# A change to a kernel

A Trainium2 kernel in raw Bass. Each change is traced through the code before it is run; then its result is given, and at the end why.

## The inputs

From the reference program:

~~~python
kernel_name = 'mk_macaron_d1_jaxref_r4_1d248c'
_drawn_inputs = setup_inputs
def setup_inputs(seed: int=0):
    np.random.seed(seed)
    _w = jnp.asarray
    def _L0_attn_setup():
        import jax, jax.numpy as jnp
        import numpy as np
        import math
        B, S, D = (4, 512, 256)
        H = 16
        HD = D // H
        DL = 64
        LAMBDA_DECAY = 0.01
        key = jax.random.key(seed)
        ks = jax.random.split(key, 8)
        sc = lambda fan_in: 1.0 / math.sqrt(fan_in)
        return {'x': jax.random.normal(ks[0], (B, S, D), dtype=jnp.float32), 'W_q': jax.random.normal(ks[1], (D, D), dtype=jnp.float32) * sc(D), 'W_k': jax.random.normal(ks[2], (D, D), dtype=jnp.float32) * sc(D), 'W_v': jax.random.normal(ks[3], (D, D), dtype=jnp.float32) * sc(D), 'W_o': jax.random.normal(ks[4], (D, D), dtype=jnp.float32) * sc(D), 'W_down_kv': jax.random.normal(ks[5], (D, DL), dtype=jnp.float32) * sc(D), 'W_up_k': jax.random.normal(ks[6], (DL, D), dtype=jnp.float32) * sc(DL), 'W_up_v': jax.random.normal(ks[7], (DL, D), dtype=jnp.float32) * sc(DL)}
    _L0_attn_in = _L0_attn_setup()
    def _L0_ffn_setup():
        import jax, jax.numpy as jnp
        import numpy as np
        EMBED = 256
        NUM_EXPERTS = 8
        TOP_K = 2
        key = jax.random.key(seed)
        ks = jax.random.split(key, 6)
        scale = EMBED ** (-0.5)
        return {'x': jax.random.normal(ks[0], (4, 1024, EMBED), jnp.float32), 'router_w': jax.random.normal(ks[1], (EMBED, NUM_EXPERTS), jnp.float32) * scale, 'router_b': jnp.zeros((NUM_EXPERTS,), jnp.float32), 'we_gate': jax.random.normal(ks[2], (NUM_EXPERTS, EMBED, EMBED), jnp.float32) * scale, 'we_up': jax.random.normal(ks[3], (NUM_EXPERTS, EMBED, EMBED), jnp.float32) * scale, 'we_down': jax.random.normal(ks[4], (NUM_EXPERTS, EMBED, EMBED), jnp.float32) * scale}
    _L0_ffn_in = _L0_ffn_setup()
    _d = {'L0_attn_x': _L0_attn_in['x'], 'L0_attn_W_q': _L0_attn_in['W_q'], 'L0_attn_W_k': _L0_attn_in['W_k'], 'L0_attn_W_v': _L0_attn_in['W_v'], 'L0_attn_W_o': _L0_attn_in['W_o'], 'L0_attn_W_down_kv': _L0_attn_in['W_down_kv'], 'L0_attn_W_up_k': _L0_attn_in['W_up_k'], 'L0_attn_W_up_v': _L0_attn_in['W_up_v'], 'L0_ffn_router_w': _L0_ffn_in['router_w'], 'L0_ffn_router_b': _L0_ffn_in['router_b'], 'L0_ffn_we_gate': _L0_ffn_in['we_gate'], 'L0_ffn_we_up': _L0_ffn_in['we_up'], 'L0_ffn_we_down': _L0_ffn_in['we_down']}
    _x0 = _d['L0_attn_x']
    _d['L0_attn_x'] = jax.random.normal(jax.random.fold_in(jax.random.key(seed), 1), (16, 1024, 256), dtype=_x0.dtype)
    del _x0
    return _d
def setup_inputs(seed=0):
    import zlib
    import numpy as np
    out = dict(_drawn_inputs(seed))
    spreads = {'L0_ffn_router_b': (0.0, 0.1)}
    factors = {}
    for name, (base, spread) in spreads.items():
        noise = np.random.default_rng([zlib.crc32(name.encode()), seed]).standard_normal(out[name].shape)
        drawn = base * np.exp(spread * noise) if base else spread * noise
        out[name] = jnp.asarray(drawn.astype(out[name].dtype))
    for name, factor in factors.items():
        out[name] = (out[name] * factor).astype(out[name].dtype)
    return out
~~~

## The kernel

This version passes the check below. Parts that the changes do not touch are left out, as marked.

~~~python
import concourse.bass as bass
from concourse import mybir
from contextlib import ExitStack
import numpy as np
F32 = mybir.dt.float32
BF16 = mybir.dt.bfloat16
F32R = mybir.dt.float32r
I32 = mybir.dt.int32
U32 = mybir.dt.uint32
ACT = mybir.ActivationFunctionType
ALU = mybir.AluOpType
AX = mybir.AxisListType
D = 256
# ... lines 14 to 17 left out
E = 8
B = 16
# ... lines 20 to 22 left out
NBLK = 272
# ... lines 24 to 27 left out
        self.engine, self.met = engine, {}
    def wait_ge(self, sem, n):
        if n > self.met.get(id(sem), 0):
            self.met[id(sem)] = n
            self.engine.wait_ge(sem, n)
class Signal:
    def __init__(self, sem, base):
        self.sem, self.base = sem, base
    def at(self, n):
        return self.sem, (self.base + n if n > 0 else 0)
class Signals:
    def __init__(self, nc, ctx):
        self.nc, self.ctx, self.sems, self.value = nc, ctx, {}, {}
    def new(self, name, total):
        if name not in self.sems:
            self.sems[name] = self.ctx.enter_context(self.nc.semaphore(name))
            self.value[name] = 0
        s = Signal(self.sems[name], self.value[name])
        self.value[name] += total
        return s
# ... lines 48 to 53 left out
        self.sem, self.n = sem, 0
    def end(self, instruction):
        instruction.then_inc(self.sem, 1)
        self.n += 1
        return self.sem, self.n
def fence(w, ends):
    for sem, n in ends:
# ... lines 61 to 73 left out
            self.P, self.EX, self.M = sb("P", [128, NT, 2]), sb("EX", [128, NT, 2]), sb("M", [128, NT, 2])
            self.first, self.fin = sb("first", [128, self.NR]), sb("fin", [128, self.NR])
class Moe:
    XB, Z, NX, NYB, CBF = 8, 4, 8, 6, 3
    def __init__(self, nc, sig, NT, xin, out, xs, ys, cst, w, begin, tag, tables=None, routes=None):
        self.nc, self.NT, self.NG, self.begin, self.xs, self.ys = nc, NT, NT // 4, begin, xs, ys
        self.cst, self.wt, self.tables, self.routed = cst, w, tables, routes is not None
# ... lines 81 to 105 left out
            self.P, self.EX, self.M = sb("P", [128, NT, 2]), sb("EX", [128, NT, 2]), sb("M", [128, NT, 2])
# ... lines 107 to 124 left out
        self.loaded = sig.new("m_loaded", 16 * (3 if self.routed else 8))
# ... lines 126 to 139 left out
        self.rows, self.gate_diff, self.gate_exp, self.gates = (
            sig.new("m_" + n, 1) for n in ("rows", "gate_diff", "gate_exp", "gates"))
# ... lines 142 to 156 left out
    def route_memory(self, sb):
        NT, Z, XB = self.NT, self.Z, self.XB
        self.xT = sb("xT", [128, Z, 2, 512])
        self.st, self.mv = sb("st", [128, Z, 4, 6]), sb("mv", [128, Z, 4, 2])
        self.ve, self.sq, self.rs = sb("ve", [128, Z, 4]), sb("sq", [128, Z, 4]), sb("rs", [128, Z, 4])
# ... lines 162 to 182 left out
    def sync(self, e, w):
        XB, NG, NX, NYB, NB = self.XB, self.NG, self.NX, self.NYB, self.NB
        fence(w, self.begin)
        for dst, src in ((self.ident[:], self.cst["ident"]), (self.misc[:], self.cst["misc"]), (self.jf[:], self.cst["jf"])):
            e.dma_start(dst, src).then_inc(self.loaded.sem, 16)
        def load(g):
            w.wait_ge(*self.scattered[g % XB].at(128 * (g // XB)))
            e.dma_start(self.X[:, g % XB], self.xv[g]).then_inc(self.x_in[g % XB].sem, 16)
# ... lines 191 to 196 left out
        else:
            for dst, src in ((self.trif[:], self.cst["tri"]), (self.rw[:], self.wt["rw"].rearrange("(k p) n -> p k n", p=128)),
                             (self.rb[:], self.wt["rb"].rearrange("(o n) -> o n", o=1).to_broadcast([128, E]))):
                e.dma_start(dst, src).then_inc(self.loaded.sem, 16)
# ... lines 201 to 211 left out
        for x in range(self.NR):
            r = e.value_load(self.padi[0:1, x:x + 1], min_val=0, max_val=self.NR * self.CAP - 128)
            e.dma_start(self.xs[bass.ds(r, 128), :], self.zero[:]).then_inc(self.padded.sem, 16)
# ... lines 215 to 222 left out
        def xload(j):
            w.wait_ge(*self.xg_turned.at(j - NX + 1))
            r = e.value_load(self.tabR[0:1, j:j + 1], min_val=0, max_val=self.NR * self.CB - 1)
            e.dma_start(self.xg[:, j % NX], self.xs[bass.ds(r * 128, 128), :]).then_inc(self.xg_in[j % NX].sem, 16)
        def combine(groups, q):
            fetch, _add, store = self.stage(groups, q)
            for g in store:
                w.wait_ge(*self.added.at(g + 1))
# ... lines 231 to 236 left out
        for j in range(NB + 2):
            if j >= 2:
                w.wait_ge(*self.y_taken.at(j - 1))
                e.dma_start(self.ys[128 * (j - 2):128 * (j - 1), :], self.yb[:, (j - 2) % NYB]).then_inc(self.y_out[(j - 2) % NYB].sem, 16)
            if j == 4 and self.tables:
                w.wait_ge(*self.rows.at(1))
                e.dma_start(self.tables[0], self.yi[:]).then_inc(self.loaded.sem, 16)
                w.wait_ge(*self.gates.at(1))
                e.dma_start(self.tables[1], self.G[:]).then_inc(self.loaded.sem, 16)
# ... lines 246 to 255 left out
    def tensor(self, e, w, bank):
        NG, NB, Z = self.NG, self.NB, self.Z
        fence(w, self.begin)
        w.wait_ge(*self.loaded.at(48 if self.routed else 96))
        for g in range(0 if self.routed else NG + 4):
            if 0 <= (i := g - 2) < NG:
                z, xb = i % Z, i % self.XB
                w.wait_ge(*self.normed.at(i + 1))
# ... lines 264 to 332 left out
    def scalar(self, e, w, bank):
# ... lines 334 to 360 left out
        for j in range(NB + 2):
# ... lines 362 to 370 left out
            if j >= 2:
# ... lines 372 to 374 left out
                e.activation(self.yb[:, i % self.NYB], bank[6 + i % 2][:, 0:D], ACT.Copy).then_inc(self.y_taken.sem, 1)
    def vector(self, e, w, bank, own):
# ... lines 377 to 381 left out
        w.wait_ge(*self.loaded.at(48 if self.routed else 96))
# ... lines 383 to 389 left out
        for g in range(0 if self.routed else NG + 4):
            if 0 <= (i := g - 4) < NG:
# ... lines 392 to 397 left out
                e.tensor_tensor(base[:, 1 - zb], base[:, zb], rkb[:, 32:40], ALU.add).then_inc(self.rk_taken.sem, 1)
# ... lines 399 to 412 left out
                e.tensor_copy(self.idx[:, xb], self.P[:, 4 * i:4 * i + 4, :]).then_inc(self.placed.sem, 1)
            if 0 <= (i := g - 3) < NG:
                z = i % Z
                w.wait_ge(*self.logits.at(i + 1))
                e.tensor_tensor(self.lg[:, z], bank[4 + i % 2][:, 0:32].rearrange("p (t e) -> p t e", t=4),
                                self.rb[:].rearrange("p (o e) -> p o e", o=1).to_broadcast([128, 4, E]), ALU.add).then_inc(self.lg_taken.sem, 1)
# ... lines 419 to 433 left out
                e.tensor_tensor(self.O[:, z], self.OH[:, z, :, 0, :], self.OH[:, z, :, 1, :], ALU.add).then_inc(self.picked.sem, 1)
            if 0 <= (i := g - 1) < NG:
                z, xb = i % Z, i % self.XB
                sq, rs, ve = self.sq[:, z, :], self.rs[:, z, :], self.ve[:, z, :]
# ... lines 438 to 451 left out
                ins.then_inc(self.normed.sem, 1)
            if g < NG:
                z, xb = g % Z, g % self.XB
                w.wait_ge(*self.x_in[xb].at(16 * (g // self.XB + 1)))
# ... lines 456 to 461 left out
                e.tensor_scalar_add(self.ve[:, z, :], self.mv[:, z, :, 1], EPS).then_inc(self.var.sem, 1)
# ... lines 463 to 509 left out
        def split_x(j):
            w.wait_ge(*self.xg_hi.at(j + 1))
            w.wait_ge(*self.gu_done.at(j - 2))
            e.tensor_tensor(self.xgT[:, j % 3, 1], bank[j % 2][:, 0:256], self.xgT[:, j % 3, 0].bitcast(F32), ALU.subtract).then_inc(self.xg_lo.sem, 1)
        def add(groups, q):
            for g in self.stage(groups, q)[1]:
                z = g % self.CBF
                w.wait_ge(*self.xc_in[z].at(16 * (g // self.CBF + 1)))
                w.wait_ge(*self.y_in[z].at(128 * (g // self.CBF + 1)))
# ... lines 519 to 524 left out
                ins.then_inc(self.added.sem, 1)
        split_x(0)
        split_x(1)
        for j in range(NB + 2):
            if j < NB:
                w.wait_ge(*self.silu.at(j + 1))
                w.wait_ge(*self.h_turned.at(j - 1))
                e.tensor_tensor(self.hb[:, j % 2], self.sg[:, j % 2], bank[2 + j % 2][:, 256:512], ALU.mult).then_inc(self.h_done.sem, 1)
            if j == 4:
                self.results(e, w, own)
            if 1 <= j < NB + 1:
# ... lines 536 to 540 left out
                e.tensor_tensor(self.hT[:, i % 2, 1], bank[4 + i % 2][:, 0:256], self.hT[:, i % 2, 0].bitcast(F32), ALU.subtract).then_inc(self.h_split.sem, 1)
# ... lines 542 to 551 left out
    def split_weight(self, e, w, i):
        dst = self.shares[i][1]
        w.wait_ge(*self.w_hi.at(i + 1))
        e.tensor_tensor(dst[1], self.wst[:, i % 4], dst[0].bitcast(F32), ALU.subtract).then_inc(self.w_lo.sem, 1)
    def results(self, e, w, own):
        P, T1, G = self.P, self.T1, self.G
# ... lines 558 to 565 left out
        e.tensor_copy(self.yi[:], P[:]).then_inc(self.rows.sem, 1)
        e.tensor_tensor(G[:, :, 1], self.M[:, :, 1], self.M[:, :, 0], ALU.subtract).then_inc(self.gate_diff.sem, 1)
# ... lines 568 to 572 left out
        e.tensor_tensor(G[:, :, 1], G[:, :, 1], G[:, :, 0], ALU.mult).then_inc(self.gates.sem, 1)
    def gpsimd(self, e, w):
# ... lines 575 to 583 left out
        def gather(groups, q, blocks):
            for g in self.stage(groups, q)[0]:
# ... lines 586 to 588 left out
                w.wait_ge(*self.rows.at(1))
                w.wait_ge(*self.added.at(g - self.CBF + 1))
                for t in range(4):
                    for k in range(2):
                        e.indirect_dma_start(
                            self.Y[:, z, 2 * t + k, :], None, self.ys[0:128 * blocks, :],
                            bass.IndirectOffsetOnAxis(ap=self.yi[:, 4 * g + t, k:k + 1], axis=0)).then_inc(self.y_in[z].sem, 16)
# ... lines 596 to 604 left out
class Attention:
    NS, NP, LEAD, DIAG = 3, 4, 4, 7
    ORDER = (0, 1, 2, 3, 7, 4, 5, 6)
    def __init__(self, nc, sig, x0, ys, tables, x1, x2, parts, mdram, xs, routes, cst, w, begin):
        self.xs, self.routes = xs, routes
        self.nc, self.x0, self.ys, self.tables, self.x1, self.x2 = nc, x0, ys, tables, x1, x2
# ... lines 611 to 617 left out
        self.P, self.Sd = sb("P", [128, NP, S]), sb("Sd", [128, 4, 8, 128])
        self.V = sb("V", [128, 2, 8, H, 17])
        self.XR, self.xT, self.lat = sb("XR", [128, 8, D]), sb("xT", [128, 2, S]), sb("lat", [DL, S])
        self.qs = sb("qs", [128, 2, 2, 512])
        self.pt = sb("pt", [128, 2, 3, 2, 512], BF16)
# ... lines 623 to 628 left out
        self.wq, self.wk, self.wo = sb("wq", [128, 2, D]), sb("wk", [128, 2, D]), sb("wo", [128, 2, D])
        self.wd, self.wuk, self.wuv = sb("wd", [128, 2, DL]), sb("wuk", [DL, D]), sb("wuv", [DL, D])
# ... lines 631 to 633 left out
        self.st, self.mv = sb("st", [128, 6]), sb("mv", [128, 8, 2])
        self.ve, self.sq, self.rs, self.half = sb("ve", [128, 8]), sb("sq", [128, 8]), sb("rs", [128, 8]), sb("half", [128, 8])
# ... lines 636 to 638 left out
        self.RX, self.rxT = sb("RX", [128, 2, 2, D]), sb("rxT", [128, 2, 256])
# ... lines 640 to 642 left out
        self.rst, self.rmv = sb("rst", [128, 2, 6]), sb("rmv", [128, 2, 2])
        self.rve, self.rsq, self.rrs = sb("rve", [128, 2]), sb("rsq", [128, 2]), sb("rrs", [128, 2])
        self.lg, self.m8, self.i8 = sb("lg", [128, 2, E]), sb("m8", [128, 2, 8]), sb("i8", [128, 2, 8], U32)
        self.OH, self.O = sb("OH", [128, 2, 2, E]), sb("O", [128, 2, E], BF16)
# ... lines 647 to 657 stand in the diff
        self.res_in, self.res_out = sig.ring("a_res_in", [32 * B] * 2), sig.ring("a_res_out", [32 * B] * 2)
        self.ones_set, self.v_ones, self.v_zero = (sig.new("a_" + n, 1) for n in ("ones_set", "v_ones", "v_zero"))
        self.w_ready = sig.new("a_w_ready", 2)
        self.added, self.var, self.normed = (sig.new("a_" + n, B * k) for n, k in (("added", 2), ("var", 1), ("normed", 1)))
        self.part_hi, self.part_lo = (sig.new("a_" + n, 16 * B) for n in ("part_hi", "part_lo"))
        self.filled, self.taken = sig.new("a_filled", len(self.unit)), sig.new("a_taken", len(self.unit))
        self.s_filled, self.s_read = sig.new("a_s_filled", 34 * NPAIR + 20 * B), sig.new("a_s_read", 34 * NPAIR + 20 * B)
        self.shifted = sig.new("a_shifted", 2 * NPAIR)
        self.m_max = sig.new("a_m_max", NPAIR)
        self.weighed, self.ou_copied = sig.new("a_weighed", 8 * NPAIR), sig.new("a_ou_copied", NPAIR)
        self.spread = sig.new("a_spread", B)
        self.r_consts = sig.new("a_r_consts", 1)
        self.r_var, self.r_normed, self.r_logits, self.r_picked = (sig.new("a_r_" + n, 4 * B) for n in ("var", "normed", "logits", "picked"))
        self.r_scattered = sig.ring("a_r_scattered", [64 * 2 * B] * 2)
    def order(self):
        NPAIR, LEAD = self.NPAIR, self.LEAD
        yield from (("weight", 0), ("weight", 1), ("weight", 2))
        yield from (i for i in self.gather_order(0) if i)
        gather, units = [(b, self.gather_order(b)) for b in range(1, B)], [(b, self.unit_order(b)) for b in range(B)]
        begun, late, outs, route, after, split = set(), [], [], [], [], None
# ... lines 678 to 683 left out
        def routing():
            for unit in list(route):
                for item in unit[1]:
                    if item is None:
                        break
                    yield item
                else:
                    route.remove(unit)
        for item in units[0][1]:
# ... lines 693 to 698 stand in the diff
        for s in range(-8 - LEAD, 8 * NPAIR + 2):
            p, kb = divmod(s, 8)
            if kb == 0 and 2 <= p + 2 < NPAIR:
                while units and units[0][0] <= (p + 2) // 8 and (p + 2 >= 4 or units[0][0]):
                    while gather and gather[0][0] <= units[0][0]:
                        yield from advance(gather)
                    yield from advance(units)
# ... lines 706 to 717 left out
            if after and after[0][0] <= s:
                split = after.pop(0)[1]
                yield from (("mturn", split), ("sub", 2 * split))
# ... lines 721 to 732 left out
            yield from routing()
            for _ in range(2 if s < 48 else 1):
                if gather and gather[0][0] - 1 in begun:
                    yield from advance(gather)
# ... lines 737 to 743 stand in the diff
                yield ("W", wp, wk)
                if wk == 7:
                    late.append((wp, self.norm_order(wp)))
        for _p, items in late:
            for item in items:
                if item:
                    yield item
                    outs.append((B - 1, self.out_order(B - 1)))
        for _b, items in outs:
            for item in items:
                if item is None:
                    yield from routing()
# ... lines 756 to 759 left out
        while route:
            yield from routing()
    def gather_order(self, b):
        if b == 0:
            yield ("load", 0)
        for half in range(2):
# ... lines 766 to 768 left out
            for k in range(2):
                yield from (("add", b, half, k), None)
        yield ("keep", b)
        yield None
        for t in range(8):
            yield from (("stats", b, t), None)
        yield from (("var", b), None, ("newton", b), None)
        for t in range(8):
            yield ("center", b, t)
# ... lines 778 to 780 left out
        for ch in range(2):
            yield from (("turn", b, ch), None)
        if b + 1 < B:
            yield ("load", b + 1)
    def unit_order(self, b):
        for ch in range(2):
# ... lines 787 to 800 stand in the diff
        for t2 in range(4):
            yield ("res", b, t2)
            if t2 % 2 == 0:
                yield from (None, ("oturn", b, t2 // 2), None)
            yield from (None, ("out", b, t2), None, ("store", b, t2), None, None, None, None)
    def route_order(self, b, t2):
        for kind, n in (("r_stats", 1), ("r_newton", 1), ("r_center", 2), ("r_turn", 3), ("r_logits", 2), ("r_pick", 2), ("r_rank", 3), ("r_place", 2)):
            yield from (*[None] * n, (kind, b, t2))
    def number(self):
        self.unit, self.s_unit, z = {}, {}, 0
        for item in self.plan:
            if item[0] in ("project", "mturn", "norm", "out", "r_logits", "r_rank"):
# ... lines 813 to 816 left out
                self.s_unit["scores", *item[1]] = z - 1
            if item[0] in ("weight", "turn", "latent", "values", "oturn", "r_turn"):
                self.unit[item] = len(self.unit)
            if item[0] == "step" and item[2]:
# ... lines 821 to 826 stand in the diff
        return self.taken.at(self.unit[item] + 1)
    def m_parts(self, p):
        return self.s_taken("mturn", p)
    def s_full(self, *item):
        return self.s_filled.at(self.s_unit[item] + 1)
# ... lines 832 to 854 left out
        return out
    def sync(self, e, w):
        NS, wt, cst = self.NS, self.w, self.cst
# ... lines 858 to 863 stand in the diff
                         (self.wuv[:], wt["upv"]), (self.wo[:], fold(wt["o"])),
                         (self.trif[:], cst["tri"]), (self.misc[:], cst["misc"]), (self.rw[:], fold(wt["rw"])),
                         (self.rb[:], wt["rb"].rearrange("(o n) -> o n", o=1).to_broadcast([128, E]))):
            e.dma_start(dst, src).then_inc(self.loaded.sem, 16)
        for kind, *at in self.plan:
            if kind == "load":
                b = at[0]
# ... lines 871 to 886 stand in the diff
                w.wait_ge(*self.part_lo.at(2 * (8 * b + i) + 2))
                for c in range(3):
                    for v in range(2):
                        dst = self.parts[b % 2, of, 8 * hf:8 * hf + 8, c, :, v, 512 * ch:512 * ch + 512]
                        e.dma_start(dst, self.pt[:, i % 2, c, v, :]).then_inc(self.parts_out[i % 2].sem, 16)
            if kind == "stack":
                p = at[0]
# ... lines 894 to 900 stand in the diff
                qd, kd = self.qst[:, 2 * s:2 * s + 2], self.kst[:, 2 * s:2 * s + 2]
                for c, (r0, r1) in enumerate(((0, 3), (3, 5), (5, 6))):
                    for r in range(r0, r1):
# ... lines 904 to 915 left out
            if kind == "res":
                b, t2 = at
                w.wait_ge(*self.x1_out.at(16 * (b + 1)))
# ... lines 919 to 921 left out
                            self.x1[b, 256 * t2:256 * t2 + 256].rearrange("(t p) d -> p t d", p=128)).then_inc(self.res_in[t2 % 2].sem, 16)
            if kind == "store":
                b, t2 = at
# ... lines 925 to 930 stand in the diff
        fence(w, self.begin)
        w.wait_ge(*self.loaded.at(240))
        w.wait_ge(*self.w_ready.at(2))
# ... lines 934 to 953 left out
        for item in self.plan:
# ... lines 955 to 971 left out
            if kind == "turn":
                b, ch = at
                w.wait_ge(*self.normed.at(b + 1))
                for k in range(2):
                    for t in range(4):
                        ins = e.transpose(to[:, 512 * k + 128 * t:512 * k + 128 * t + 128], self.XR[:, 4 * ch + t, 128 * k:128 * k + 128], self.ident[:])
                ins.then_inc(self.filled.sem, 1)
            if kind == "latent":
                b, ch = at
                w.wait_ge(*self.result("weight", 2))
                w.wait_ge(*self.result("turn", b, ch))
                for k in range(2):
                    ins = e.matmul(to[0:DL, 0:512], self.wkv[:, k, :], self.xT[:, k, 512 * ch:512 * ch + 512], start=(k == 0), stop=(k == 1))
# ... lines 985 to 996 stand in the diff
                else:
                    w.wait_ge(*self.result("latent", b, ch))
                    ins = e.matmul(of, self.wuk[:, 128 * hf:128 * hf + 128], self.lat[:, sl], start=True, stop=True)
                ins.then_inc(self.s_filled.sem, 1)
            if kind == "values":
# ... lines 1002 to 1029 left out
            if kind == "r_rank":
                b, t2 = at
                of = bank[z % 3]
# ... lines 1033 to 1050 left out
            if kind == "oturn":
                b, ch = at
# ... lines 1053 to 1077 left out
            if kind == "W":
                p, kb = at
                b = p // 8
                w.wait_ge(*self.result("values", b, 3))
# ... lines 1082 to 1091 left out
    def scalar(self, e, w, ps, bank):
# ... lines 1093 to 1095 left out
        for item in self.plan:
            kind, *at = item
            if item in self.unit:
                a = self.unit[item]
                of = slot[a % 2]
                w.wait_ge(*self.filled.at(a + 1))
            if kind == "weight" and at[0] < 2:
                e.activation(self.wT.rearrange("p (j i q) -> p j i q", j=2, i=2)[:, :, at[0], :],
                             of[:, 0:256].rearrange("p (j q) -> p j q", j=2), ACT.Copy).then_inc(self.taken.sem, 1)
            if kind == "weight" and at[0] == 2:
                e.activation(self.wkv[:], of[:, 0:128].rearrange("p (k n) -> p k n", k=2), ACT.Copy).then_inc(self.taken.sem, 1)
            if kind == "turn":
# ... lines 1108 to 1114 stand in the diff
                b, ch = at
                if b:
                    w.wait_ge(*self.full("values", b - 1, 3))
                e.activation(self.lat[:, 512 * ch:512 * ch + 512], of[0:DL, 0:512], ACT.Copy).then_inc(self.taken.sem, 1)
            if kind == "cast":
                b, i, c = at
                j = 8 * b + i
                w.wait_ge(*(self.part_lo.at(2 * j + 1) if c else self.s_taken("project", b, i)))
                w.wait_ge(*self.parts_out[j % 2].at(96 * (j // 2)))
                e.activation(self.pt[:, j % 2, c], self.qs[:, i % 2], ACT.Copy).then_inc(self.part_hi.sem, 1)
            if kind == "values":
# ... lines 1126 to 1128 left out
                e.activation(self.V[:, b % 2, 2 * t2:2 * t2 + 2, :, 0:16], of[:, 0:512].rearrange("p (t h d) -> p t h d", t=2, h=H), ACT.Copy).then_inc(self.taken.sem, 1)
            if kind == "r_turn":
# ... lines 1131 to 1134 left out
                e.activation(self.rxT[:].rearrange("p k t -> p (k t)"), of[:, 0:512], ACT.Copy).then_inc(self.taken.sem, 1)
            if kind == "oturn":
                b, ch = at
                if ch or b:
                    w.wait_ge(*self.s_full("out", b if ch else b - 1, 1 if ch else 3))
                e.activation(self.OF[:], of.rearrange("p (k t) -> p k t", k=2), ACT.Copy).then_inc(self.taken.sem, 1)
            if kind == "step" and at[1]:
                p, kb = at[1]
                for hh in (1, 0):
# ... lines 1144 to 1146 left out
                    e.activation(self.P[:, i % NP, :], slot[a % 2], ACT.Exp).then_inc(self.taken.sem, 1)
            if kind == "W" and at[1] == 7:
                p = at[0]
                w.wait_ge(*self.weighed.at(8 * p + 8))
                w.wait_ge(*(self.s_full("norm", p - 2) if p >= 2 else self.result("weight", 2)))
                e.activation(self.Ou[:, p % 2], bank[3], ACT.Copy).then_inc(self.ou_copied.sem, 1)
    def vector(self, e, w, ps, bank, own):
        XR, ve, mv = self.XR, self.ve, self.mv
# ... lines 1155 to 1158 left out
        w.wait_ge(*self.loaded.at(240))
# ... lines 1160 to 1162 left out
        k = own.end(e.tensor_scalar_mul(first[:], self.misc[:, 0:NR], float(self.routes.CAP)))
        w.wait_ge(*k)
        based = own.end(e.tensor_copy(base[:, 0, :], first[:, 0:E]))
        e.tensor_tensor(self.wk[:], self.wk[:], self.wv, ALU.add).then_inc(self.w_ready.sem, 1)
# ... lines 1167 to 1175 stand in the diff
                w.wait_ge(*k)
                last = own.end(e.bn_aggr(mv[:, t, :], self.st[:]))
            if kind == "var":
                w.wait_ge(*last)
                e.tensor_scalar_add(ve[:], mv[:, :, 1], EPS).then_inc(self.var.sem, 1)
            if kind == "step" and at[0]:
                p, o = at[0]
                for hh in range(2):
                    for u in range(2):
                        of = bank[z % 3].rearrange("p (b k) -> p b k", k=128)
                        z += 1
                        w.wait_ge(*self.s_filled.at(z))
                        if o == self.DIAG:
                            if p >= 2:
                                w.wait_ge(*self.full("T", p - 2, 7, hh))
                            for t in range(4):
                                ins = e.tensor_tensor_reduce(self.Sd[:, (2 * p + hh) % 4, 4 * u + t, :], of[:, t], self.Dm[:], 1.0, LOWEST, ALU.mult, ALU.max,
                                                             accum_out=self.mab[:, 1, 8 * hh + 4 * u + t:8 * hh + 4 * u + t + 1])
                            ins.then_inc(self.s_read.sem, 1)
                        else:
                            w.wait_ge(*self.m_max.at(p - 1))
                            e.tensor_reduce(self.mx[:, p % 2, hh, 8 * o + 4 * u:8 * o + 4 * u + 4], of, op=ALU.max, axis=AX.X).then_inc(self.s_read.sem, 1)
# ... lines 1198 to 1206 left out
            if kind == "mturn":
                p = at[0]
                of, mp = bank[z % 3], self.mp[:, p % 2]
                m, rest = of[0:16, 0:128], of[0:16, 128:256]
# ... lines 1211 to 1219 left out
                e.scalar_tensor_tensor(mp[:, 2], rest, -1.0, mp[:, 1], ALU.mult, ALU.subtract).then_inc(self.s_read.sem, 1)
# ... lines 1221 to 1232 left out
            if kind == "r_logits":
                b, t2 = at
                of = bank[z % 3][:, 0:2 * E].rearrange("p (t e) -> p t e", t=2)
# ... lines 1236 to 1245 left out
            if kind == "r_rank":
                b, t2 = at
                u = 4 * b + t2
                of, rk, pr = bank[z % 3], bank[z % 3][:, 4 * E:6 * E], bank[z % 3][:, 8 * E:12 * E].rearrange("p (t k e) -> p t k e", t=2, k=2)
# ... lines 1250 to 1259 left out
                e.tensor_reduce(self.routes.P[:, 8 * b + 2 * t2:8 * b + 2 * t2 + 2, :], pr, op=ALU.add, axis=AX.X).then_inc(self.s_read.sem, 1)
# ... lines 1261 to 1267 left out
            if kind == "project":
                b, i = at
                of, ch = bank[z % 3], i % 2
                z += 1
                w.wait_ge(*self.s_filled.at(z))
                w.wait_ge(*self.part_lo.at(2 * (8 * b + i - 1)))
# ... lines 1274 to 1276 left out
            if kind == "norm":
                p = at[0]
                b, h = p // 8, 32 * (p % 8)
                of = bank[z % 3]
# ... lines 1281 to 1287 left out
                k = own.end(e.reciprocal(self.rc[:], of.rearrange("p (t c x) -> p t c x", t=4, c=4)[:, :, :, 16]))
                w.wait_ge(*k)
                for qh in range(2):
                    ins = e.tensor_tensor(self.OT[:, b % 2, 4 * qh:4 * qh + 4, h:h + 32].rearrange("p t (h x) -> p t h x", h=2), on[:, :, :, qh, 0:16],
                                          self.rc[:].rearrange("p t (h q) -> p t h q", q=2)[:, :, :, qh:qh + 1].to_broadcast([128, 4, 2, 16]), ALU.mult)
                ins.then_inc(self.s_read.sem, 1)
            if kind == "out":
                b, t2 = at
                u = 4 * b + t2
                of = bank[z % 3]
                z += 1
                w.wait_ge(*self.s_filled.at(z))
                w.wait_ge(*self.res_in[t2 % 2].at(16 * (u // 2 + 1)))
                w.wait_ge(*self.res_out[t2 % 2].at(16 * (u // 2)))
                w.wait_ge(*self.r_normed.at(u - 1))
                e.tensor_tensor(self.ob[:, t2 % 2], of, self.res[:, t2 % 2], ALU.add).then_inc(self.s_read.sem, 1)
# ... lines 1304 to 1325 stand in the diff
                w.wait_ge(*got)
                ins = e.tensor_tensor(x, x, y, ALU.add)
                if k:
                    ins.then_inc(self.added.sem, 1)
                else:
                    w.wait_ge(*own.end(ins))
            if kind == "newton":
                b = at[0]
                rs, sq, ve = self.rs[:], self.sq[:], self.ve[:]
                w.wait_ge(*self.var.at(b + 1))
                k = own.end(e.tensor_tensor(rs, ve, self.half[:], ALU.pow))
                w.wait_ge(*k)
                k = own.end(e.tensor_tensor(sq, rs, rs, ALU.mult))
                w.wait_ge(*k)
                k = own.end(e.tensor_tensor(sq, sq, ve, ALU.mult))
                w.wait_ge(*k)
# ... lines 1342 to 1355 stand in the diff
                e.tensor_tensor(pt[:, j % 2, 2] if c else self.qs[:, i % 2], self.qs[:, i % 2], pt[:, j % 2, c], ALU.subtract).then_inc(self.part_lo.sem, 1)
            if kind == "r_newton":
                b, t2 = at
                u = 4 * b + t2
                rs, sq, ve = self.rrs[:], self.rsq[:], self.rve[:]
                w.wait_ge(*self.r_var.at(u + 1))
                k = own.end(e.tensor_tensor(rs, ve, self.half[:, 0:2], ALU.pow))
                w.wait_ge(*k)
                k = own.end(e.tensor_tensor(sq, rs, rs, ALU.mult))
                w.wait_ge(*k)
                k = own.end(e.tensor_tensor(sq, sq, ve, ALU.mult))
                w.wait_ge(*k)
                k = own.end(e.tensor_scalar(sq, sq, -0.5, 1.5, ALU.mult, ALU.add))
                w.wait_ge(*k)
                r_spread = own.end(e.tensor_tensor(rs, rs, sq, ALU.mult))
            if kind == "r_center":
# ... lines 1372 to 1375 left out
                for t in range(2):
                    ins = e.tensor_scalar(self.RX[:, u % 2, t, :], self.ob[:, t2 % 2, 256 * t:256 * t + 256], self.rmv[:, t, 0:1], self.rrs[:, t:t + 1], ALU.subtract, ALU.mult)
                ins.then_inc(self.r_normed.sem, 1)
            if kind == "r_pick":
# ... lines 1380 to 1385 stand in the diff
                e.tensor_copy(self.routes.M[:, tt, :], self.m8[:, :, 0:2])
                k = own.end(e.tensor_copy(self.routes.EX[:, tt, :], self.i8[:, :, 0:2]))
                w.wait_ge(*k)
# ... lines 1389 to 1392 left out
                e.tensor_tensor(self.O[:], self.OH[:, :, 0, :], self.OH[:, :, 1, :], ALU.add).then_inc(self.r_picked.sem, 1)
            if kind == "r_place":
# ... lines 1395 to 1398 left out
                w.wait_ge(*own.end(e.tensor_copy(self.idx[:, u % 2], self.routes.P[:, 8 * b + 2 * t2:8 * b + 2 * t2 + 2, :])))
                for t in range(2):
                    for c in range(2):
                        e.indirect_dma_start(self.xs, bass.IndirectOffsetOnAxis(ap=self.idx[:, u % 2, t, c:c + 1], axis=0),
                                             self.RX[:, u % 2, t, :], None).then_inc(self.r_scattered[u % 2].sem, 16)
            if kind == "sub":
# ... lines 1405 to 1408 left out
                e.tensor_tensor(sd, sd, self.m[:, p % 2, 8 * hh:8 * hh + 8].rearrange("p (t o) -> p t o", o=1).to_broadcast([128, 8, 128]),
                                ALU.subtract).then_inc(self.shifted.sem, 1)
# ... lines 1411 to 1424 left out
def program(nc, a, cst, out):
    x, wq, wk, wv, wo, wdn, wuk, wuv, rw, rb, eg, eu, ed = a
    NT = B * S // 128
    with ExitStack() as ctx:
# ... lines 1429 to 1433 left out
        ys = nc.dram_tensor("ys", [NBLK * 128, D], F32).ap()
        parts = nc.dram_tensor("parts", [2, 2, H, 3, HD, 2, S], BF16).ap()
        mdram = nc.dram_tensor("mdram", [2, 3, 2, 8, 128], BF16).ap()
        tables = [nc.dram_tensor(f"table{i}", [128, NT, 2], dt).ap() for i, dt in enumerate((U32, F32))]
# ... lines 1438 to 1441 left out
        sig = Signals(nc, ctx)
        own = Steps(ctx.enter_context(nc.semaphore("dve_steps")))
# ... lines 1444 to 1498 left out
~~~

## The check

Each version is built for the chip and then run in the instruction-level simulator with its race detector on. The run must end, and the outputs must be finite and agree with the reference within bounds. A version can fail by a data race, a semaphore race, a deadlock, NaN or inf, wrong values, a read of memory that it has not written, or a refusal by the build. The simulator fills memory that was never written with NaN and refuses most reads of bytes that still belong to an earlier tile. The race detector takes semaphore waits and drains, with what follows from them, as order. Queue order serves between TensorE's matmuls and transposes, except in the row-tile case below; on another engine it does not order a compute instruction's write after an earlier compute instruction's read, whatever the distance. It also counts as data races, when nothing orders them, two engines on one PSUM bank and 32-partition quadrant, reads included; two matmuls from different row tiles of one tiling mode into one bank and quadrant; and two Pool instructions in which different Q7 cores both read or both write the same 16 partitions, the cores being counted from each operand's start partition. A wait on an engine's compute instruction covers its earlier compute instructions. Most reads of SBUF or PSUM bytes last written under another tensor's name are refused, padding included.

## Change 1, to the kernel above

~~~diff
--- before.py
+++ after.py
@@ -647,11 +647,13 @@
         self.idx = sb("idx", [128, 2, 2, 2], U32)
         self.yib, self.gab = sb("yib", [128, 8, 2], U32), sb("gab", [128, 8, 2])
         self.rows = self.xT[:].rearrange("p k (t d) -> p (k t) d", d=D)
+        self.rows2 = self.P[:, 0:2].rearrange("p a (r d) -> p (a r) d", d=D)
         ctx.close()
         self.plan = list(self.order())
         self.number()
         self.loaded, self.x_in = sig.new("a_loaded", 16 * 15), sig.new("a_x_in", 48 * B)
-        self.y_in, self.x1_out = sig.new("a_y_in", 256 * B), sig.new("a_x1_out", 16 * B)
+        self.y_in, self.x1_out = sig.new("a_y_in", 256 * B - 128), sig.new("a_x1_out", 16 * B)
+        self.y_first = sig.new("a_y_first", 128)
         self.m_out, self.parts_out = sig.new("a_m_out", 16 * NPAIR), sig.ring("a_parts_out", [96 * 4 * B] * 2)
         self.stacked = sig.ring("a_stacked", [144 * n for n in shares_of(NPAIR, NS)])
         self.m_rows = sig.ring("a_m_rows", [64 * n for n in shares_of(NPAIR, NS)])
@@ -693,6 +695,11 @@
             if item:
                 yield item
             if item == ("send", 0, 3):
+                break
+        for item in units[0][1]:
+            if item:
+                yield item
+            if item == ("values", 0, 3):
                 break
         for p in range(2):
             yield ("stack", p)
@@ -737,7 +744,7 @@
                 if units and s >= 64 * units[0][0] - 76 and not (gather and gather[0][0] <= units[0][0]):
                     for item in advance(units):
                         yield item
-                        if item[0] == "project" and item[2] == 5:
+                        if item[0] == "project" and item[2] == (3 if item[1] else 5):
                             begun.add(item[1])
             if 0 < s <= 8 * NPAIR:
                 wp, wk = divmod(s - 1, 8)
@@ -787,14 +794,17 @@
             yield from (("latent", b, ch), None)
         for i in range(8):
             yield from (("project", b, i), None, ("cast", b, i, 0), None, ("rest", b, i, 0))
-            if i % 4:
+            if i and (i != 4 or b):
                 yield ("send", b, i - 1)
             yield from (None, None, ("cast", b, i, 1), None, ("rest", b, i, 1), None)
-            if i == (5 if b else 3):
+            if i == (7 if b else 3):
                 for t2 in range(4):
-                    yield from (("values", b, t2), None)
-            if i % 4 == 3:
-                yield from (None, ("send", b, i))
+                    yield ("values", b, t2)
+                    if t2 == 2:
+                        yield ("send", b, i)
+                    yield None
+        if not b:
+            yield ("send", b, 7)
     def norm_order(self, p):
         yield from (None, ("norm", p))
     def out_order(self, b):
@@ -821,6 +831,12 @@
                 p, kb = item[2]
                 for hh in (1, 0):
                     self.unit["T", p, kb, hh] = len(self.unit)
+    def projection(self, b, i):
+        return (i // 4, i // 2 % 2, i % 2) if b else (i // 2 % 2, i // 4, i % 2)
+    def by_vector(self, b, i, c):
+        return b == 0 and i < 4
+    def turned_read(self, b):
+        return self.s_full("project", b, 3 if b else 5)
     def full(self, *item):
         return self.filled.at(self.unit[item] + 1)
     def result(self, *item):
@@ -858,6 +874,7 @@
         fence(w, self.begin)
         def fold(a):
             return a.rearrange("(k p) n -> p k n", p=128)
+        self.load_batch(e, 0)
         for dst, src in ((self.ident[:], cst["ident"]), (self.decay[:, 0], cst["decn"]), (self.decay[:, 1], cst["decp"]),
                          (self.Dm[:], cst["dm"]), (self.wq[:], fold(wt["q"])), (self.wk[:], fold(wt["k"])),
                          (self.wv, fold(wt["v"])), (self.wd[:], fold(wt["down"])), (self.wuk[:], wt["upk"]),
@@ -871,16 +888,14 @@
                 if b:
                     w.wait_ge(*self.full("turn", b - 1, 1))
                     w.wait_ge(*self.added.at(2 * b))
-                e.dma_start(self.XR[:], self.x0[b].rearrange("(t p) d -> p t d", p=128)).then_inc(self.x_in.sem, 16)
-                e.dma_start(self.yib[:], self.tables[0][:, 8 * b:8 * b + 8, :]).then_inc(self.x_in.sem, 16)
-                e.dma_start(self.gab[:], self.tables[1][:, 8 * b:8 * b + 8, :]).then_inc(self.x_in.sem, 16)
+                    self.load_batch(e, b)
             if kind == "keep":
                 b = at[0]
                 w.wait_ge(*self.added.at(2 * b + 2))
                 e.dma_start(self.x1[b].rearrange("(t p) d -> p t d", p=128), self.XR[:]).then_inc(self.x1_out.sem, 16)
             if kind == "send":
                 b, i = at
-                hf, of, ch = i // 4, i // 2 % 2, i % 2
+                of, hf, ch = self.projection(b, i)
                 if b >= 2:
                     for s in range(NS):
                         w.wait_ge(*self.stacked[s].at(144 * len(range(s, 8 * (b - 1), NS))))
@@ -894,7 +909,7 @@
                 b, s = p // 8, p % NS
                 w.wait_ge(*self.ones_set.at(1))
                 for i in range(2):
-                    w.wait_ge(*self.parts_out[i].at(96 * (4 * b + (4 if p % 8 >= 4 else 2))))
+                    w.wait_ge(*self.parts_out[i].at(96 * (4 * b + (2 if p < 4 else 4))))
                 w.wait_ge(*self.ended(p - NS))
                 src, done = self.parts[b % 2], self.stacked[s].sem
                 h = 2 * (p % 8)
@@ -925,6 +940,10 @@
                 w.wait_ge(*self.s_taken("out", b, t2))
                 e.dma_start(self.x2[b, 256 * t2:256 * t2 + 256].rearrange("(t p) d -> p t d", p=128),
                             self.ob[:, t2 % 2].rearrange("p (t d) -> p t d", t=2)).then_inc(self.res_out[t2 % 2].sem, 16)
+    def load_batch(self, e, b):
+        e.dma_start(self.XR[:], self.x0[b].rearrange("(t p) d -> p t d", p=128)).then_inc(self.x_in.sem, 16)
+        e.dma_start(self.yib[:], self.tables[0][:, 8 * b:8 * b + 8, :]).then_inc(self.x_in.sem, 16)
+        e.dma_start(self.gab[:], self.tables[1][:, 8 * b:8 * b + 8, :]).then_inc(self.x_in.sem, 16)
     def tensor(self, e, w, ps, bank):
         NS, NP, V = self.NS, self.NP, bank[3]
         slot = (ps[:, 2048:3072], ps[:, 3072:4096])
@@ -985,12 +1004,12 @@
                 ins.then_inc(self.filled.sem, 1)
             if kind == "project":
                 b, i = at
-                hf, of_k, ch = i // 4, i // 2 % 2, i % 2
+                keys, hf, ch = self.projection(b, i)
                 sl = slice(512 * ch, 512 * ch + 512)
                 w.wait_ge(*self.s_read.at(z - 2))
                 of = bank[z % 3]
                 z += 1
-                if not of_k:
+                if not keys:
                     w.wait_ge(*self.result("turn", b, ch))
                     for k in range(2):
                         ins = e.matmul(of, self.wq[:, k, 128 * hf:128 * hf + 128], self.xT[:, k, sl], start=(k == 0), stop=(k == 1))
@@ -1108,7 +1127,7 @@
                 b, ch = at
                 w.wait_ge(*self.added.at(2 * b + 2))
                 if b:
-                    w.wait_ge(*self.s_full("project", b - 1, 5))
+                    w.wait_ge(*self.turned_read(b - 1))
                     w.wait_ge(*self.full("latent", b - 1, 1))
                 e.activation(self.xT[:, :, 512 * ch:512 * ch + 512], of.rearrange("p (k t) -> p k t", k=2), ACT.Copy).then_inc(self.taken.sem, 1)
             if kind == "latent":
@@ -1167,9 +1186,34 @@
         e.tensor_scalar_mul(self.wq[:], self.wq[:], 1.0 / 16.0).then_inc(self.w_ready.sem, 1)
         last, z = None, 0
         for kind, *at in self.plan:
+            if kind == "add" and not at[0]:
+                _b, half, k = at
+                rows = (self.rows2 if half else self.rows).rearrange("p (t k) d -> p t k d", k=2)
+                w.wait_ge(*self.x_in.at(48))
+                w.wait_ge(*(self.y_first if half else self.y_in).at(128))
+                if k:
+                    w.wait_ge(*last)
+                for t in range(4):
+                    ins = e.scalar_tensor_tensor(XR[:, 4 * half + t], rows[:, t, k], self.gab[:, 4 * half + t, k:k + 1], XR[:, 4 * half + t], ALU.mult, ALU.add)
+                if k:
+                    ins.then_inc(self.added.sem, 1)
+                else:
+                    last = own.end(ins)
+            if kind == "center" and not at[0]:
+                _b, t = at
+                w.wait_ge(*self.spread.at(1))
+                w.wait_ge(*self.x1_out.at(16))
+                ins = e.tensor_scalar(XR[:, t, :], XR[:, t, :], mv[:, t, 0:1], self.rs[:, t:t + 1], ALU.subtract, ALU.mult)
+                if t == 7:
+                    ins.then_inc(self.normed.sem, 1)
+            if kind == "rest" and self.by_vector(*at):
+                b, i, c = at
+                j = 8 * b + i
+                w.wait_ge(*self.part_hi.at(2 * j + c + 1))
+                e.tensor_tensor(self.pt[:, j % 2, 2] if c else self.qs[:, i % 2], self.qs[:, i % 2], self.pt[:, j % 2, c], ALU.subtract).then_inc(self.part_lo.sem, 1)
             if kind == "stats":
                 b, t = at
-                w.wait_ge(*self.added.at(2 * b + 2))
+                w.wait_ge(*self.added.at(2 * b + (2 if b or t >= 4 else 1)))
                 if t:
                     w.wait_ge(*last)
                 k = own.end(e.bn_stats(self.st[:], XR[:, t, :]))
@@ -1304,22 +1348,23 @@
     def gpsimd(self, e, w, own):
         fence(w, self.begin)
         pt = self.pt
-        w.wait_ge(*self.loaded.at(240))
         w.wait_ge(*own.end(e.memset(self.half[:], -0.5)))
         for kind, *at in self.plan:
             if kind == "gather":
                 b, half, t = at
+                rows = self.rows if b or not half else self.rows2
                 w.wait_ge(*self.x_in.at(48 * (b + 1)))
-                w.wait_ge(*self.added.at(2 * b + half))
                 if b:
-                    w.wait_ge(*self.s_full("project", b - 1, 5))
+                    w.wait_ge(*self.added.at(2 * b + half))
+                if b:
+                    w.wait_ge(*self.turned_read(b - 1))
                     w.wait_ge(*self.full("latent", b - 1, 1))
                 for k in range(2):
-                    e.indirect_dma_start(self.rows[:, 2 * t + k, :], None, self.ys,
-                                         bass.IndirectOffsetOnAxis(ap=self.yib[:, 4 * half + t, k:k + 1], axis=0)).then_inc(self.y_in.sem, 16)
-            if kind == "add":
+                    e.indirect_dma_start(rows[:, 2 * t + k, :], None, self.ys,
+                                         bass.IndirectOffsetOnAxis(ap=self.yib[:, 4 * half + t, k:k + 1], axis=0)).then_inc((self.y_in if b or not half else self.y_first).sem, 16)
+            if kind == "add" and at[0]:
                 b, half, k = at
-                w.wait_ge(*self.y_in.at(128 * (2 * b + half + 1)))
+                w.wait_ge(*self.y_in.at(128 * (2 * b + half)))
                 y = self.rows.rearrange("p (t k) d -> p t k d", k=2)[:, :, k]
                 x = self.XR[:, 4 * half:4 * half + 4]
                 got = own.end(e.tensor_tensor(y, y, self.gab[:, 4 * half:4 * half + 4, k:k + 1].to_broadcast([128, 4, D]), ALU.mult))
@@ -1342,14 +1387,14 @@
                 k = own.end(e.tensor_scalar(sq, sq, -0.5, 1.5, ALU.mult, ALU.add))
                 w.wait_ge(*k)
                 e.tensor_tensor(rs, rs, sq, ALU.mult).then_inc(self.spread.sem, 1)
-            if kind == "center":
+            if kind == "center" and at[0]:
                 b, t = at
                 w.wait_ge(*self.spread.at(b + 1))
                 w.wait_ge(*self.x1_out.at(16 * (b + 1)))
                 ins = e.tensor_scalar(self.XR[:, t, :], self.XR[:, t, :], self.mv[:, t, 0:1], self.rs[:, t:t + 1], ALU.subtract, ALU.mult)
                 if t == 7:
                     ins.then_inc(self.normed.sem, 1)
-            if kind == "rest":
+            if kind == "rest" and not self.by_vector(*at):
                 b, i, c = at
                 j = 8 * b + i
                 w.wait_ge(*self.part_hi.at(2 * j + c + 1))
@@ -1380,6 +1425,7 @@
                 b, t2 = at
                 u = 4 * b + t2
                 tt = slice(8 * b + 2 * t2, 8 * b + 2 * t2 + 2)
+                w.wait_ge(*self.loaded.at(240))
                 w.wait_ge(*self.r_logits.at(u + 1))
                 if u:
                     w.wait_ge(*self.s_taken("r_rank", (u - 1) // 4, (u - 1) % 4))
~~~

### Trace

1. Hunks in order.
- `rows2` views `P[:, 0:2]`. `y_first` is a new semaphore, and `y_in` loses 128.
- The start-up order gains a loop that ends at `("values", 0, 3)`.
- `begun` triggers on project 3 for b >= 1.
- `unit_order` moves the sends and values.
- `projection`, `by_vector`, `turned_read` and `load_batch` are new.
- Sync loads batch 0 ahead of the 15 constants.
- The stack wait becomes 2 for p < 4, else 4.
- TensorE and the xT writer use the helpers.
- VectorE takes batch 0's `add`, `center`, and `rest` for i < 4.
- GpSimd drops its first `loaded` wait, gathers half 1 of batch 0 into `rows2`, and waits `loaded` in `r_pick`.

2. Shapes of `rows2`. `P` is `[128, NP, S]` with NP 4. Two slots of 1024 floats split by d=256 make 8 rows of 256, and `2 * t + k` runs 0 to 7. The add's `(t k)` rearrangement gives t 0..3 and k 0..1, so each operand is [128, 256].

3. Semaphore counts for the gathers. Batch 0 half 0 adds 4 x 2 x 16 = 128 to `y_in`; half 1 adds 128 to `y_first`. Batch 1 half 0 brings `y_in` to 256, and `128 * (2 * b + half)` is 256. Half 1 gives 384. At b=15, half 1, it is 128 x 31 = 3968, which is 256 x 16 - 128. Can batch 1's gathers meet the wait at 128? They wait `added.at(2)`, which VectorE raises after that wait, so no.

4. VectorE `add` for batch 0. The operand order of `scalar_tensor_tensor` agrees with the one in `mturn`; all operands are SBUF from partition 0. It needs XR and gab, two of the three DMAs on `x_in`, waited at 48. `load_batch(e, 0)` follows `fence(w, self.begin)`, as before. Pass k=1 reads the XR that k=0 wrote, and `w.wait_ge(*last)` stands between; `last` is that half's own k=0 step, since nothing lies between them in the plan. `added` reaches 1 after half 0 and 2 after half 1. GpSimd's value 3 comes only after its wait for 2.

5. Could the gathered bytes be overwritten while read? xT is next written by the ScalarE turn, which waits `added.at(2)`. P is next written by Exp, far down the chain through normed, turns, projects and stacks. Whether `wv` or `wT` is a view into P is in left-out lines; both are used without `[:]`. Nothing printed places them there.

6. `stats` and `center`. Rows 0..3 wait `added` 1, which completes half 0; rows 4..7 wait 2. `center` on VectorE waits `spread` 1 and `x1_out` 16, so the in-place write follows the DMA that keeps XR. Its write after the `bn_stats` read is covered because each `bn_stats` end is waited before `bn_aggr`. Does batch 1's `bn_aggr` overwrite `mv` under a read by batch 0's center? It waits `added.at(4)`, which descends from load 1, which waits for the turn, which waits `normed` 1 from that center. That is a semaphore chain. `rs` is rewritten by GpSimd only after `var.at(2)`, which covers VectorE's earlier work.

7. The plan, batch 0. Trips i=1,2,3 emit sends 0,1,2. After i=3 come values 0,1,2, send 3, then values 3. At i=4 no send; i=5,6,7 emit 4,5,6; the tail emits 7. Eight sends, once each. The first loop breaks at send 3; the list still holds the generator, so the second continues to values 3. Then stacks 0 and 1 follow. For b >= 1, i=1..7 emit 0..6, and send 7 falls at t2 == 2 after i=7. Also complete.

8. `projection` against consumers. For b=0, i=0..3 are query and key of half 0, so heads 0..7 exist after sends 0..3: two per ring, 192. Stacks p=0..3 use heads up to 7, and `2 if p < 4` is right. From p=4 it asks for 384, and for b=1 it asks 96 x 8 = 768, all sends. For b >= 1, i=0..3 are queries and 4..7 keys, so two per ring would bring no keys, and waiting for all is enough. Sync and TensorE use the same helper. VectorE's project body is partly left out, but its printed line takes only `ch = i % 2`, equal in both orders, so nothing printed there depends on query versus key.

9. Last readers of xT: queries and latent. Batch 0's last query is i=5, later batches' is i=3; `turned_read` says exactly that, and `latent` is waited too. `lat` is read by keys and values. The next batch's latent on ScalarE follows cast (b,7) in the same stream, whose wait on the project read covers TensorE's read of `lat` even for batch 0, where values come early.

10. `rest` split over two engines, both raising `part_lo`. VectorE raises 1..8, GpSimd from 9. Can GpSimd's 9 land before 8? Its wait is `part_hi` 9, from cast (0,4,0), which waits VectorE's project 4; that stands after rest (0,3,1) on VectorE, and a wait covers an engine's earlier ones. No race. `qs` reuse waits `part_lo.at(2 * (8 * b + i - 1))`. `pt` is rewritten only after `parts_out`, itself after `part_lo`. The subtract takes one fp32 and one bf16 SBUF operand, legal on VectorE.

11. Hang? Cast j waits for send j-2. Cast (0,5,0) needs send 3, in the plan before project 4. Cast (b,0,0) needs send 6 of the previous unit and cast (b,1,0) needs send 7, both emitted. Every VectorE `rest` waits a cast earlier in the plan. `begun` for batch 0 fires at project 5, still ahead, because start-up stops after i=3. An earlier start of the gather at project 3 waits only on earlier plan items.

12. The removed `loaded` wait. GpSimd's early items use half, yib, gab, XR, ve and pt; none of these is among the 15 constants. Batch 1's load overwrites gab after `added` 2, and yib is free then as well. `r_pick` takes the wait back. Some later GpSimd lines are left out; they follow TensorE and VectorE work that waits 240.

13. Weighing: no printed line yields a fault. The riskiest new access is the gather into `P[:, 0:2]` with no `added` wait. Its read is closed by `(self.y_first if half else self.y_in).at(128)`, and its reuse by the `added` chain. The residual doubt is hidden aliasing of `wv` or `wT`. The forecast is a pass.

Verdict before the run: it passes the check (chance of passing: 76 in 100).

### Result

The version passed the check. It also gave the right result on a Trainium2 chip.

## Why change 1 passed

A near version failed with a semaphore race:

~~~text
SemaphoreRace: DVE (I-30408) waits for semaphore $170 a_y_in >= 128, which can be met by Pool (I-113030) (incremented it to 16), Pool (I-113033) (incremented it to 32), Pool (I-113036) (incremented it to 48), Pool (I-113039) (incremented it to 64), Pool (I-113042) (incremented it to 80), Pool (I-113045) (incremented it to 96), Pool (I-113048) (incremented it to 112), Pool (I-113051) (incremented it to 128) and also by Pool (I-113054) (incremented it to 144), Pool (I-113057) (incremented it to 160), Pool (I-113060) (incremented it to 176), Pool (I-113063) (incremented it to 192), Pool (I-113066) (incremented it to 208), Pool (I-113069) (incremented it to 224), Pool (I-113072) (incremented it  [cut]
~~~

From that version to this one:

~~~diff
--- before.py
+++ after.py
@@ -653,5 +653,6 @@
         self.number()
         self.loaded, self.x_in = sig.new("a_loaded", 16 * 15), sig.new("a_x_in", 48 * B)
-        self.y_in, self.x1_out = sig.new("a_y_in", 256 * B), sig.new("a_x1_out", 16 * B)
+        self.y_in, self.x1_out = sig.new("a_y_in", 256 * B - 128), sig.new("a_x1_out", 16 * B)
+        self.y_first = sig.new("a_y_first", 128)
         self.m_out, self.parts_out = sig.new("a_m_out", 16 * NPAIR), sig.ring("a_parts_out", [96 * 4 * B] * 2)
         self.stacked = sig.ring("a_stacked", [144 * n for n in shares_of(NPAIR, NS)])
@@ -1190,5 +1191,5 @@
                 rows = (self.rows2 if half else self.rows).rearrange("p (t k) d -> p t k d", k=2)
                 w.wait_ge(*self.x_in.at(48))
-                w.wait_ge(*self.y_in.at(128 * (half + 1)))
+                w.wait_ge(*(self.y_first if half else self.y_in).at(128))
                 if k:
                     w.wait_ge(*last)
@@ -1361,8 +1362,8 @@
                 for k in range(2):
                     e.indirect_dma_start(rows[:, 2 * t + k, :], None, self.ys,
-                                         bass.IndirectOffsetOnAxis(ap=self.yib[:, 4 * half + t, k:k + 1], axis=0)).then_inc(self.y_in.sem, 16)
+                                         bass.IndirectOffsetOnAxis(ap=self.yib[:, 4 * half + t, k:k + 1], axis=0)).then_inc((self.y_in if b or not half else self.y_first).sem, 16)
             if kind == "add" and at[0]:
                 b, half, k = at
-                w.wait_ge(*self.y_in.at(128 * (2 * b + half + 1)))
+                w.wait_ge(*self.y_in.at(128 * (2 * b + half)))
                 y = self.rows.rearrange("p (t k) d -> p t k d", k=2)[:, :, k]
                 x = self.XR[:, 4 * half:4 * half + 4]
~~~

The fragile place is batch 0's two gathers. This change lets half 1 start early: GpSimd now keeps `w.wait_ge(*self.added.at(2 * b + half))` only under `if b:`, and half 1 lands in `rows2` instead of `rows`. Both halves' indirect DMAs can therefore be in flight together.

In the near version both raised `y_in`, and VectorE waited `self.y_in.at(128 * (half + 1))`. Eight DMAs of half 0 bring 128, but half 1's eight can raise the same count, so 128 does not say that half 0 has landed. The message says this: DVE's wait for `a_y_in >= 128` can be met by Pool increments up to 128 and also by those taking it to 144 and on.

The passing version gives half 1 `y_first`, and VectorE waits `(self.y_first if half else self.y_in).at(128)`. Only half 0's increments can then reach 128 on `y_in`: batch 1's gathers wait `added.at(2)`, which VectorE raises after both of its gather waits. Later waits become `128 * (2 * b + half)`, and the total `256 * B - 128`.

Before change 1 one semaphore sufficed, because half 1's gather waited `added.at(1)`, raised after half 0 was consumed. The rule comes from the message; the Trainium skill's DMA page gives the same: one semaphore per in-flight slot, not per stream.

The trace in hindsight. Step 3 decided it. It recounted 128 on each semaphore, 256 and 384 for batch 1, and 3968 for batch 15 half 1, and asked whether batch 1's gathers could meet the wait at 128; `added.at(2)` closes that. It did not say why half 1 needs its own semaphore, which is what the near run shows. Step 13 ranked the `rows2` access riskiest and cited the right wait.

Step 5 left possible aliasing of `wv` or `wT` with P to left-out lines; step 8 likewise rests partly on VectorE's unseen project lines. The pass, in the simulator and on the chip, settles both for this program.

To carry over. When a change removes the wait that kept two groups of DMAs apart, check that no wait for the first group's count on a shared semaphore can be met by the second group's increments; where one can, give each group in flight its own semaphore.
